# Four-tile branch groups in the TensorE loops of both aggregation phases, and the end of the second phase's loop

A Trainium2 kernel in raw Bass, reviewed for correctness before it was run.

## The reference

~~~python
import numpy as np
import jax
import jax.numpy as jnp
def _softmax(x, axis=-1):
    return jax.nn.softmax(x, axis=axis)
def _gelu(x):
    return jax.nn.gelu(x, approximate=True)
def _silu(x):
    return jax.nn.silu(x)
def _sigmoid(x):
    return jax.nn.sigmoid(x)
def _layernorm(x, axis=-1, eps=1e-05):
    m = jnp.mean(x, axis=axis, keepdims=True)
    v = jnp.var(x, axis=axis, keepdims=True)
    return (x - m) / jnp.sqrt(v + eps)
def _scatter_add(tgt, idx, src, axis=0):
    return tgt.at[idx].add(src)
def _segment_sum(src, seg, n):
    return jax.ops.segment_sum(src, seg, n)
kernel_name = 'mk_gnn_ffn_d1_gnn_r16_c94e8f'
def setup_inputs(seed: int=0):
    np.random.seed(seed)
    _w = jnp.asarray
    def _rec_inputs():
        import jax
        import jax.numpy as jnp
        _gk = jax.random.key(seed)
        x = -0.000364 + 1 * jax.random.normal(jax.random.fold_in(_gk, 1), (3125, 768), jnp.float32)
        src = jax.random.randint(jax.random.fold_in(_gk, 2), (50000,), 0, 3125, jnp.int32)
        dst = jax.random.randint(jax.random.fold_in(_gk, 3), (50000,), 0, 3125, jnp.int32)
        _o = jnp.argsort(dst, stable=True)
        src = src[_o]
        dst = dst[_o]
        return (x, src, dst)
    x, src, dst = _rec_inputs()
    def _L0_gnn_setup():
        import jax, jax.numpy as jnp
        import numpy as np
        N = 1250
        E_RAND = 20000
        NEG_SLOPE = 0.2
        def gat_layer(x, W, a_src, a_dst, bias, src, dst, heads, out_c, concat):
            n = x.shape[0]
            h = (x @ W).reshape(n, heads, out_c)
            al_s = jnp.einsum('nhc,hc->nh', h, a_src)
            al_d = jnp.einsum('nhc,hc->nh', h, a_dst)
            e = jax.nn.leaky_relu(al_s[src] + al_d[dst], NEG_SLOPE)
            m = jax.ops.segment_max(e, dst, num_segments=n)
            ex = jnp.exp(e - m[dst])
            z = jax.ops.segment_sum(ex, dst, num_segments=n)
            alpha = ex / (z[dst] + 1e-16)
            msg = h[src] * alpha[:, :, None]
            out = jax.ops.segment_sum(msg, dst, num_segments=n)
            out = out.reshape(n, heads * out_c) if concat else out.mean(axis=1)
            return out + bias
        key = jax.random.key(seed)
        ks = jax.random.split(key, 10)
        x = jax.random.normal(ks[0], (N, 768), dtype=jnp.float32)
        src = jax.random.randint(ks[1], (E_RAND,), 0, N)
        dst = jax.random.randint(ks[2], (E_RAND,), 0, N)
        loop = jnp.arange(N)
        edge_index = jnp.stack([jnp.concatenate([src, loop]), jnp.concatenate([dst, loop])])
        s = 1.0 / np.sqrt(768.0)
        W1 = jax.random.normal(ks[3], (768, 768), dtype=jnp.float32) * s
        a_src1 = jax.random.normal(ks[4], (8, 96), dtype=jnp.float32) * 0.1
        a_dst1 = jax.random.normal(ks[5], (8, 96), dtype=jnp.float32) * 0.1
        b1 = jnp.zeros((768,), dtype=jnp.float32)
        W2 = jax.random.normal(ks[6], (768, 768), dtype=jnp.float32) * s
        a_src2 = jax.random.normal(ks[7], (1, 768), dtype=jnp.float32) * 0.1
        a_dst2 = jax.random.normal(ks[8], (1, 768), dtype=jnp.float32) * 0.1
        b2 = jnp.zeros((768,), dtype=jnp.float32)
        return {'x': x, 'edge_index': edge_index, 'W1': W1, 'a_src1': a_src1, 'a_dst1': a_dst1, 'b1': b1, 'W2': W2, 'a_src2': a_src2, 'a_dst2': a_dst2, 'b2': b2}
    _L0_gnn_all = _L0_gnn_setup()
    _L0_gnn_in = {k: v for k, v in _L0_gnn_all.items() if k in ('W1', 'a_src1', 'a_dst1', 'b1', 'W2', 'a_src2', 'a_dst2', 'b2')}
    del _L0_gnn_all
    def _L0_ffn_setup():
        import jax, jax.numpy as jnp
        import numpy as np
        B, T, C, H, E, TOPK, DR = (2, 128, 768, 192, 8, 2, 24)
        def _normalize(v, axis=-1, eps=1e-12):
            return v / jnp.maximum(jnp.linalg.norm(v, axis=axis, keepdims=True), eps)
        key = jax.random.key(seed)
        ks = jax.random.split(key, 16)
        std = 0.02
        n = lambda k, shape, s=std: (s * jax.random.normal(k, shape)).astype(jnp.float32)
        emb = jax.random.normal(ks[3], (E, DR), dtype=jnp.float32)
        emb = emb / (jnp.linalg.norm(emb, axis=-1, keepdims=True) + 1e-08)
        return {'x': jax.random.normal(ks[0], (B, T, C), dtype=jnp.float32), 'router_w': n(ks[1], (E, C)), 'probe_w': n(ks[2], (DR, C)), 'router_emb': emb, 'fatigue': jnp.zeros((E,), jnp.float32), 'energy': jnp.ones((E,), jnp.float32), 'w_fast1': n(ks[4], (E, C, H)), 'w_slow1': n(ks[5], (E, C, H)), 'h_fast1': n(ks[6], (E, C, H), 0.005), 'm_gate1': jax.random.uniform(ks[7], (E,), dtype=jnp.float32), 'b1': jnp.zeros((E, H), jnp.float32), 'w_fast2': n(ks[8], (E, H, C)), 'w_slow2': n(ks[9], (E, H, C)), 'h_fast2': n(ks[10], (E, H, C), 0.005), 'm_gate2': jax.random.uniform(ks[11], (E,), dtype=jnp.float32), 'b2': jnp.zeros((E, C), jnp.float32)}
    _L0_ffn_all = _L0_ffn_setup()
    _L0_ffn_in = {k: v for k, v in _L0_ffn_all.items() if k in ('router_w', 'probe_w', 'router_emb', 'fatigue', 'energy', 'w_fast1', 'w_slow1', 'h_fast1', 'm_gate1', 'b1', 'w_fast2', 'w_slow2', 'h_fast2', 'm_gate2', 'b2')}
    del _L0_ffn_all
    return {'x': x, 'src': src, 'dst': dst, 'L0_gnn_W1': _L0_gnn_in['W1'], 'L0_gnn_a_src1': _L0_gnn_in['a_src1'], 'L0_gnn_a_dst1': _L0_gnn_in['a_dst1'], 'L0_gnn_b1': _L0_gnn_in['b1'], 'L0_gnn_W2': _L0_gnn_in['W2'], 'L0_gnn_a_src2': _L0_gnn_in['a_src2'], 'L0_gnn_a_dst2': _L0_gnn_in['a_dst2'], 'L0_gnn_b2': _L0_gnn_in['b2'], 'L0_ffn_router_w': _L0_ffn_in['router_w'], 'L0_ffn_probe_w': _L0_ffn_in['probe_w'], 'L0_ffn_router_emb': _L0_ffn_in['router_emb'], 'L0_ffn_fatigue': _L0_ffn_in['fatigue'], 'L0_ffn_energy': _L0_ffn_in['energy'], 'L0_ffn_w_fast1': _L0_ffn_in['w_fast1'], 'L0_ffn_w_slow1': _L0_ffn_in['w_slow1'], 'L0_ffn_h_fast1': _L0_ffn_in['h_fast1'], 'L0_ffn_m_gate1': _L0_ffn_in['m_gate1'], 'L0_ffn_b1': _L0_ffn_in['b1'], 'L0_ffn_w_fast2': _L0_ffn_in['w_fast2'], 'L0_ffn_w_slow2': _L0_ffn_in['w_slow2'], 'L0_ffn_h_fast2': _L0_ffn_in['h_fast2'], 'L0_ffn_m_gate2': _L0_ffn_in['m_gate2'], 'L0_ffn_b2': _L0_ffn_in['b2']}
def reference(x, src, dst, L0_gnn_W1, L0_gnn_a_src1, L0_gnn_a_dst1, L0_gnn_b1, L0_gnn_W2, L0_gnn_a_src2, L0_gnn_a_dst2, L0_gnn_b2, L0_ffn_router_w, L0_ffn_probe_w, L0_ffn_router_emb, L0_ffn_fatigue, L0_ffn_energy, L0_ffn_w_fast1, L0_ffn_w_slow1, L0_ffn_h_fast1, L0_ffn_m_gate1, L0_ffn_b1, L0_ffn_w_fast2, L0_ffn_w_slow2, L0_ffn_h_fast2, L0_ffn_m_gate2, L0_ffn_b2):
    import jax
    import jax.numpy as jnp
    def _L0_gnn_ref(x, edge_index, W1, a_src1, a_dst1, b1, W2, a_src2, a_dst2, b2):
        import jax, jax.numpy as jnp
        import numpy as np
        N = 1250
        E_RAND = 20000
        NEG_SLOPE = 0.2
        def gat_layer(x, W, a_src, a_dst, bias, src, dst, heads, out_c, concat):
            n = x.shape[0]
            h = (x @ W).reshape(n, heads, out_c)
            al_s = jnp.einsum('nhc,hc->nh', h, a_src)
            al_d = jnp.einsum('nhc,hc->nh', h, a_dst)
            e = jax.nn.leaky_relu(al_s[src] + al_d[dst], NEG_SLOPE)
            m = jax.ops.segment_max(e, dst, num_segments=n)
            ex = jnp.exp(e - m[dst])
            z = jax.ops.segment_sum(ex, dst, num_segments=n)
            alpha = ex / (z[dst] + 1e-16)
            msg = h[src] * alpha[:, :, None]
            out = jax.ops.segment_sum(msg, dst, num_segments=n)
            out = out.reshape(n, heads * out_c) if concat else out.mean(axis=1)
            return out + bias
        src, dst = (edge_index[0], edge_index[1])
        h = gat_layer(x, W1, a_src1, a_dst1, b1, src, dst, heads=8, out_c=96, concat=True)
        h = jax.nn.elu(h)
        out = gat_layer(h, W2, a_src2, a_dst2, b2, src, dst, heads=1, out_c=768, concat=False)
        return out
    def _L0_ffn_ref(x, router_w, probe_w, router_emb, fatigue, energy, w_fast1, w_slow1, h_fast1, m_gate1, b1, w_fast2, w_slow2, h_fast2, m_gate2, b2):
        import jax, jax.numpy as jnp
        import numpy as np
        B, T, C, H, E, TOPK, DR = (2, 128, 768, 192, 8, 2, 24)
        def _normalize(v, axis=-1, eps=1e-12):
            return v / jnp.maximum(jnp.linalg.norm(v, axis=axis, keepdims=True), eps)
        Bd, Td, Cd = x.shape
        logits = jnp.einsum('btc,ec->bte', x, router_w)
        tok_proxy = x.mean(axis=-1, keepdims=True)
        router_gain = jnp.linalg.norm(router_emb, axis=-1)
        base_bias = 0.02 * tok_proxy
        gain_bias = 0.02 * tok_proxy * router_gain
        tok_unit = _normalize(jnp.einsum('btc,dc->btd', x, probe_w))
        align_bias = 0.02 * jnp.einsum('btd,ed->bte', tok_unit, _normalize(router_emb))
        logits = logits + base_bias + gain_bias + align_bias + 0.1 * energy - 0.1 * fatigue
        g, idx = jax.lax.top_k(logits, TOPK)
        gates = jax.nn.softmax(g, axis=-1)
        N = Bd * Td
        gates_full = jnp.zeros((N, E), x.dtype).at[jnp.arange(N)[:, None], idx.reshape(N, TOPK)].set(gates.reshape(N, TOPK))
        flat_x = x.reshape(N, Cd)
        def body(acc, p):
            wf1, ws1, hf1, mg1, bb1, wf2, ws2, hf2, mg2, bb2, ge = p
            W1 = wf1 + mg1 * ws1 + hf1
            h = jnp.square(jnp.maximum(flat_x @ W1 + bb1, 0.0))
            W2 = wf2 + mg2 * ws2 + hf2
            y = h @ W2 + bb2
            return (acc + ge[:, None] * y, None)
        out, _ = jax.lax.scan(body, jnp.zeros((N, Cd), x.dtype), (w_fast1, w_slow1, h_fast1, m_gate1, b1, w_fast2, w_slow2, h_fast2, m_gate2, b2, gates_full.T))
        return out.reshape(Bd, Td, Cd)
    edge_index = jnp.stack([src, dst])
    x = x + _L0_gnn_ref(_layernorm(x, axis=-1), edge_index, L0_gnn_W1, L0_gnn_a_src1, L0_gnn_a_dst1, L0_gnn_b1, L0_gnn_W2, L0_gnn_a_src2, L0_gnn_a_dst2, L0_gnn_b2)
    x = x + _L0_ffn_ref(_layernorm(x, axis=-1)[None], L0_ffn_router_w, L0_ffn_probe_w, L0_ffn_router_emb, L0_ffn_fatigue, L0_ffn_energy, L0_ffn_w_fast1, L0_ffn_w_slow1, L0_ffn_h_fast1, L0_ffn_m_gate1, L0_ffn_b1, L0_ffn_w_fast2, L0_ffn_w_slow2, L0_ffn_h_fast2, L0_ffn_m_gate2, L0_ffn_b2)[0]
    return x
_drawn_inputs = setup_inputs
def setup_inputs(seed=0):
    import zlib
    import numpy as np
    out = dict(_drawn_inputs(seed))
    spreads = {'L0_gnn_b1': (0.0, 0.1),
     'L0_gnn_b2': (0.0, 0.1),
     'L0_ffn_fatigue': (0.0, 0.49),
     'L0_ffn_energy': (1.0, 0.555),
     'L0_ffn_b1': (0.0, 0.382),
     'L0_ffn_b2': (0.0, 0.1)}
    factors = {'L0_gnn_a_dst2': 2.677, 'L0_ffn_probe_w': 6.951, 'L0_ffn_router_emb': 7.343}
    for name, (base, spread) in spreads.items():
        noise = np.random.default_rng([zlib.crc32(name.encode()), seed]).standard_normal(out[name].shape)
        drawn = base * np.exp(spread * noise) if base else spread * noise
        out[name] = jnp.asarray(drawn.astype(out[name].dtype))
    for name, factor in factors.items():
        out[name] = (out[name] * factor).astype(out[name].dtype)
    return out
~~~

## The kernel before

This version passed the check below.

Parts that the change does not touch are left out, as marked.

~~~python
import concourse.bass as bass
from concourse import mybir
from contextlib import ExitStack
P = 128
N, C, E = 3125, 768, 50000
NB = -(-N // P)
NP = NB * P
KC = C // P
NT = 392
EP = NT * P
RING = 14
UN = 14
BATCH = 7
AHEAD = 4
WIN = 64
WIN_BITS = 6
GUESS = 0x5f3759df
NW = NP // WIN
WPB = P // WIN
TURNS = NT // UN
PICKS = 6
LOOKS = 3
PER = PICKS // LOOKS
GATHERS = UN - PICKS
GT = 8
GROUPS = NT // GT
GPB = 4
LOOK_BLOCKS = GROUPS // GPB
FB = LOOK_BLOCKS + 5
GF = 4
FIRST_GROUPS = (LOOK_BLOCKS + 3) * GPB
LOOKED = FIRST_GROUPS * GF
PACE = 8
SCORES_FROM = 5
QUOTA = 3
ROW_GROUPS = ((0, 4), (4, 4), (8, 4), (12, 4), (16, 4), (20, 2), (22, 2), (24, 1))
LO = 2 * GPB
# ... lines 38 to 40 left out
US = 7
SCAN_AT = 8
STORES_BEFORE1 = 10
EARLY = 8
OPEN_AT1 = 15
HEADS = (8, 1)
ROW = 776
HALF = ROW // 2
HC = ROW // 8
CHUNK = C // 2
ZC = 8
NE, HID, DR = 8, 192, 24
EH = NE * HID
W1_UNITS = EH * KC // C
UNITS = W1_UNITS + 2 * NE
LATE = UNITS - EARLY
SB = 5
XB = 4
RB = 7
PLACES = 4
TOP = 2
HB = HID - P
TILES = (TOP * NP + NE * (P - 1)) // P
TU = 3
RW = NE + DR + NE + 1
NEG = -1e30
SLOPE = 0.2
LN_EPS = 1e-5
f32, i32, u32, u16, bf16 = mybir.dt.float32, mybir.dt.int32, mybir.dt.uint32, mybir.dt.uint16, mybir.dt.bfloat16
ALU = mybir.AluOpType
ACT = mybir.ActivationFunctionType
AX = mybir.AxisListType.X
# ... lines 73 to 88 left out
def gnn_ffn(nc, io, out):
    with ExitStack() as ctx:
        def sb(name, shape, dt=f32):
            return ctx.enter_context(nc.sbuf_tensor(name, shape, dt))
        part_sems, parts_run = [], [0]
        ids = sorted(nc.free_semaphores)
        def sem(name):
            half = len(ids) // 2
            assert len(part_sems) < half
            part_sems.append(nc.alloc_semaphore(name=name, num=ids[parts_run[0] % 2 * half + len(part_sems)]))
# ... lines 99 to 104 left out
        def dram(name, shape):
            return nc.dram_tensor(name, shape, f32).ap()
        score_tab = dram("score_tab", (NP, HEADS[0]))
        lo_rows = nc.dram_tensor("lo_rows", (EP,), bf16).ap()
# ... lines 109 to 133 left out
        def agg_part(n):
            agg_at[0] += n
            assert agg_at[0] <= 2 * ROW + 6 * C
            return work[:, agg_at[0] - n:agg_at[0]]
        onehot = agg_part(UN * WIN).rearrange("p (a n) -> p a n", a=UN)
        next_x = [agg_part(WIN) for _ in range(2)]
        zeros = agg_part(CHUNK + ZC)
        wgf = wg[:, :, :].rearrange("p k n -> p (k n)")
        hot_open = wgf[:, 0:NW * WIN]
        msg_rows = ([ring[:, k * ROW:(k + 1) * ROW] for k in range(7)] + [agg_part(ROW) for _ in range(4)]
                    + [wgf[:, NW * WIN:NW * WIN + ROW]])
        sg = tmp[0].rearrange("p (a n) -> p a n", a=AHEAD)
        iota_f = sb("iota_f", [P, P])
        ident = sb("ident", [P, P])
        bit_value = sb("bit_value", [1, UN])
        src_p = sb("src_p", [P, NT], i32)
        src_t = sb("src_t", [P, NT], i32)
# ... lines 151 to 157 left out
        open_tile = sb("open_tile", [P, 1], i32)
        dst_open = sb("dst_open", [P, NW])
        ex_open = sb("ex_open", [P, NW])
        open_bits = sb("open_bits", [1, TURNS], i32)
        first_idx = sb("first_idx", [P, NB], i32)
# ... lines 163 to 173 left out
        acc = ctx.enter_context(nc.psum_tensor("acc", [P, 4, 512], f32))
        tps = ctx.enter_context(nc.psum_tensor("tps", [P, 2, 512], f32))
        mps = ctx.enter_context(nc.psum_tensor("mps", [P, 2, 512], f32))
# ... lines 177 to 216 left out
        def attention_weights(st, l, k, j, w, vec, prod):
            H = HEADS[l]
# ... lines 219 to 225 left out
        KEPT = at[0]
        assert KEPT + 2 * C <= spare.shape[1]
        def setup():
            misc, made = sem("setup_in"), sem("setup_pool")
            with nc.Block() as block:
# ... lines 231 to 236 left out
                def _(pool):
                    st = Steps(pool, made)
                    nc.gpsimd.iota(iota_f[:, :], pattern=[[1, P]], base=0, channel_multiplier=0,
                                   allow_small_or_imprecise_dtypes=True)
                    for k in range(UN):
                        nc.gpsimd.memset(bit_value[:, k:k + 1], float(1 << k))
                    st.step(nc.gpsimd.memset(ident[:, :], 0.0))
                    nc.gpsimd.affine_select(out=ident[:, :], in_=ident[:, :], compare_op=ALU.not_equal, fill=1.0,
                                            base=0, pattern=[[-1, P]], channel_multiplier=1)
        def features():
            H = HEADS[0]
            L = "_f0"
# ... lines 249 to 265 left out
            LP = NT // 4
# ... lines 267 to 292 left out
            with nc.Block() as block:
# ... lines 294 to 329 left out
                def _(pool):
# ... lines 331 to 344 left out
                    pool.wait_ge(open_set, 1)
                    pool.indirect_dma_start(open_rows.bitcast(i32)[0:NW, :], None, io["dst_rows"],
                                            bass.IndirectOffsetOnAxis(ap=open_tile[0:NW, 0:1], axis=0)).then_inc(open_in, 16)
                @block.vector
                def _(dve):
                    st = Steps(dve, chain_v)
                    V = nc.vector
# ... lines 352 to 372 left out
                    def openings():
# ... lines 374 to 383 left out
                        V.tensor_scalar(below, below, pcol, None, ALU.is_lt)
                        st.step(V.tensor_tensor(more.rearrange("a (t k) -> a t k", k=UN), more.rearrange("a (t k) -> a t k", k=UN),
                                                bit_value[:, :].unsqueeze(1).to_broadcast([1, TURNS, UN]), ALU.mult))
                        V.tensor_reduce(before, below, AX, ALU.add)
                        st.step(V.tensor_reduce(row_scan[0:1, 0, 0:TURNS], more.rearrange("a (t k) -> a t k", k=UN), AX, ALU.add))
                        V.tensor_scalar(win_dst, pcol, float(WIN), None, ALU.mult)
                        V.tensor_copy(open_bits[:, :], row_scan[0:1, 0, 0:TURNS])
# ... lines 391 to 425 left out
                    for b in range(NB):
# ... lines 427 to 457 left out
                        if b == 14:
                            dve.wait_ge(open_in, 16)
                            st.step(V.tensor_copy(open_f[0:NW, :], open_rows.bitcast(i32)[0:NW, :]))
                            st.step(V.tensor_scalar(open_f[0:NW, :], open_f[0:NW, :], win_dst[0:NW, :], None, ALU.subtract))
                            dve.sem_inc(open_set, 1)
                        if b == 20:
                            dve.wait_ge(open_ps, 1)
                            st.step(V.tensor_copy(dst_open[:, :], index_ps[:, 0:NW]))
                    shifts(NB - 1)
                    for g in range(NB // SB):
# ... lines 468 to 472 left out
                def _(pe):
# ... lines 474 to 506 left out
                    for b in range(NB):
# ... lines 508 to 515 left out
                        if b == 16:
                            pe.wait_ge(row_copied, 1)
                            pe.wait_ge(open_set, 2)
                            nc.tensor.transpose(index_ps[:, 0:NW], open_f[0:NW, :], ident[0:NW, 0:NW]).then_inc(open_ps, 1)
                        for n in range(chunks(b - 1), chunks(b)):
                            node_scores(n // KC, n % KC)
# ... lines 522 to 561 left out
        def features_next():
            H = HEADS[0]
            L = "_f1"
# ... lines 565 to 582 left out
            with nc.Block() as block:
# ... lines 584 to 614 left out
                def _(dve):
                    st = Steps(dve, chain_v)
                    V = nc.vector
# ... lines 618 to 706 left out
        def products_scores_first():
            H = HEADS[0]
            L = "_p"
# ... lines 710 to 722 left out
            EW = NT * 8
# ... lines 724 to 728 left out
            W = H * NB
# ... lines 730 to 736 left out
            R = NT // 4
# ... lines 738 to 740 left out
            with nc.Block() as block:
# ... lines 742 to 851 left out
                def _(act):
# ... lines 853 to 873 left out
                    def picks(first):
                        for half in range(0, GPB, 2):
                            for turn in range(half, half + 2):
                                G = first + turn
# ... lines 878 to 881 left out
                            for turn in range(half, half + 2):
                                G = first + turn
# ... lines 884 to 909 left out
                def _(dve):
                    st = Steps(dve, chain_v)
                    V = nc.vector
# ... lines 913 to 982 left out
        def products_scores():
            L = "_q"
# ... lines 985 to 1016 left out
            R = NT // 4
            rows = spot_r(4 * P).rearrange("p (c n) -> p c n", c=4)
            look = (tps, mps)
            with nc.Block() as block:
                @block.gpsimd
                def _(pool):
# ... lines 1023 to 1032 left out
                    for j in range(LATE + 1):
# ... lines 1034 to 1039 left out
                        if j == OPEN_AT1:
                            pool.wait_ge(ex_st, 16)
                            pool.indirect_dma_start(open_rows[0:NW, :], None, edge_ex[1].rearrange("(t q) h -> t (q h)", q=P),
                                                    bass.IndirectOffsetOnAxis(ap=open_tile[0:NW, 0:1], axis=0)).then_inc(open_in, 16)
                @block.sync
                def _(sp):
# ... lines 1046 to 1093 left out
                def _(pe):
# ... lines 1095 to 1129 left out
                    def openings_out():
                        pe.wait_ge(open_in, 16)
                        nc.tensor.transpose(tps[:, 1, 0:NW], open_rows[0:NW, :], ident[0:NW, 0:NW]).then_inc(open_ps, 1)
                    steps = {(LOOK_BLOCKS1, 0): lambda: carry_out(0, dst_s[:, NT - 1:NT]),
                             (LOOK_BLOCKS1, 1): lambda: carry_back(0, 2),
# ... lines 1135 to 1150 left out
                def _(act):
# ... lines 1152 to 1176 left out
                    for b in range(NB):
# ... lines 1178 to 1189 left out
                        if b == LOOK_BLOCKS1 + 6:
                            act.wait_ge(open_ps, 1)
                            nc.scalar.activation(ex_open[:, :], tps[:, 1, 0:NW], ACT.Copy).then_inc(exT_ready, 1)
                    assert j == LATE
                    for sl in range(2):
                        act.wait_ge(st_out[sl], 16 + 16 * (NB // 2 + 1 - sl))
                @block.vector
                def _(dve):
                    st = Steps(dve, chain_v)
                    V = nc.vector
# ... lines 1200 to 1261 left out
        def aggregate():
            H = HEADS[0]
            L = "_a0"
# ... lines 1265 to 1269 left out
            ex = values(1, H)
            ex_ps = [mps[:, h, 0:UN * H].rearrange("p (t h) -> p t h", h=H) for h in range(2)]
            iota_ps = tps[:, 1, 0:WIN]
            rows = msg_rows + [edges[:, j * ROW:(j + 1) * ROW] for j in range(RING - len(msg_rows))]
            hot_x = hot_open.rearrange("p (b n) -> p b n", b=NW)
            with nc.Block() as block:
                @block.gpsimd
                def _(pool):
                    nc.gpsimd.memset(zeros, 0.0).then_inc(zero_set, 1)
                    for t in range(NT):
                        k = t % UN
                        if t >= UN:
                            pool.wait_ge(tile_mm, t - UN + 2)
                        pool.indirect_dma_start(rows[k], None, feat_tab[0],
                                                bass.IndirectOffsetOnAxis(ap=src_t[:, t:t + 1], axis=0)).then_inc(row_in[k], 16)
                @block.vector
                def _(dve):
                    V = nc.vector
                    near = iota_ps.unsqueeze(1)
                    def hots(i, j):
                        first = i * UN + j * BATCH
                        if i > 0:
                            dve.wait_ge(batch_mm, i * 2 + j)
# ... lines 1293 to 1295 left out
                    def weights(i):
                        if i >= 2:
                            dve.wait_ge(msg_ready, (i - 1) * UN)
                        V.tensor_copy(ex_ps[i % 2], ex[:, i * UN:(i + 1) * UN, :]).then_inc(ex_set, 1)
                    def messages(i, j):
                        if j == 0:
# ... lines 1302 to 1311 left out
                    weights(0)
                    V.tensor_tensor(hot_x, near.to_broadcast([P, NW, WIN]),
                                    dst_open[:, :].unsqueeze(2).to_broadcast([P, NW, WIN]), ALU.is_equal).then_inc(table_ready, 1)
                    for i in range(TURNS):
                        for j in range(2):
                            if i > 0:
                                hots(i, j)
                            if j == 1 and i < TURNS - 1:
                                weights(i + 1)
                            messages(i, j)
                @block.tensor
                def _(pe):
                    def sums(hot, k, bank, start):
                        row = rows[k]
                        for c in range(WPB):
                            m = nc.tensor.matmul(acc[c * WIN:(c + 1) * WIN, bank, 0:HALF], hot, row[:, c * HALF:(c + 1) * HALF],
                                                 start=start, stop=True, skip_group_check=True)
                            if c == 0 and not start and k % BATCH == 0:
                                m.then_inc(batch_mm, 1)
                        return m
                    def added(i, k, bank):
                        if k % BATCH == 0:
                            pe.wait_ge(hot_ready, i * 2 + (k // BATCH + 1))
                        pe.wait_ge(msg_ready, i * UN + (k + 1))
                        sums(onehot[:, k, :], k, bank, False).then_inc(tile_mm, 1)
                    def opened(b, k, bank):
                        pe.wait_ge(open_ready, b)
                        pe.wait_ge(flushed, b)
                        sums(next_x[bank], k, bank, True).then_inc(open_mm, 1)
                    pe.wait_ge(zero_set, 1)
                    for c in range(WPB):
                        m = nc.tensor.matmul(acc[c * WIN:(c + 1) * WIN, 0, 0:HALF], zeros[:, 0:WIN], zeros[:, 0:HALF], start=True, stop=True,
                                             skip_group_check=True)
                    m.then_inc(open_mm, 1)
                    bits_reg = [pe.alloc_register("bits0")]
                    regs = [pe.alloc_register(f"open0_{j}") for j in range(3)]
                    bank_reg = pe.alloc_register("bank0")
                    pe.reg_mov(bank_reg, 0)
                    def single(i, k, b0, b1):
                        bank = pe.snap(bank_reg, min_val=0, max_val=1)
                        with pe.If(bank > 0):
                            added(i, k, 1)
                        with pe.Else():
                            added(i, k, 0)
                        with pe.If(b1 > b0):
                            with pe.Fori(b0 + 1, b1 + 1) as b:
                                pe.reg_mov(bank_reg, b & 1)
                                bank = pe.snap(bank_reg, min_val=0, max_val=1)
                                with pe.If(bank > 0):
                                    opened(b, k, 1)
                                with pe.Else():
                                    opened(b, k, 0)
                    with pe.Fori(0, TURNS) as i:
                        pe.load(bits_reg, open_bits[0:1, ds(i, 1)])
                        bits = pe.snap(bits_reg[0], min_val=0, max_val=(1 << UN) - 1)
                        for k in range(0, UN, 2):
                            with pe.If((bits & (3 << k)) > 0):
                                pe.load(regs, pair_ends[0:1, ds(i * (UN * 4) + k * 4, 3)])
                                b0, b1, b2 = [pe.snap(r, min_val=0, max_val=NW - 1) for r in regs]
                                single(i, k, b0, b1)
                                single(i, k + 1, b1, b2)
                            with pe.Else():
                                bank = pe.snap(bank_reg, min_val=0, max_val=1)
                                with pe.If(bank > 0):
                                    added(i, k, 1)
                                    added(i, k + 1, 1)
                                with pe.Else():
                                    added(i, k, 0)
                                    added(i, k + 1, 0)
                    nc.tensor.matmul(tps[0:32, 0, 0:1], iota_f[:, 0:32], iota_f[:, 0:1], start=True, stop=True,
                                     skip_group_check=True).then_inc(open_mm, 1)
                @block.scalar
                def _(act):
                    def next_hot(q):
                        if q < NW:
                            if q >= 3:
                                act.wait_ge(open_mm, q - 1)
                            nc.scalar.activation(next_x[q % 2], hot_open[:, q * WIN:(q + 1) * WIN], ACT.Copy).then_inc(open_ready, 1)
                    act.sem_inc(flushed, 1)
                    act.wait_ge(table_ready, 1)
                    next_hot(1)
                    next_hot(2)
                    for b in range(NB):
                        if b >= 2:
                            act.wait_ge(st_out[b % 2], b // 2 * 16)
                        for w in range(WPB):
                            q = b * WPB + w
                            act.wait_ge(open_mm, q + 2)
                            for c in range(WPB):
                                ins = nc.scalar.activation(raw[b % 2][w * WIN:(w + 1) * WIN, c * HALF:(c + 1) * HALF],
                                                           acc[c * WIN:(c + 1) * WIN, q % 2, 0:HALF], ACT.Copy)
                            ins.then_inc(flushed, 1)
                            next_hot(q + 3)
                        act.wait_ge(flushed, (b + 1) * WPB + 1)
                        act.dma_start(agg_raw[b * P:(b + 1) * P, :], raw[b % 2]).then_inc(st_out[b % 2], 16)
                    for j in range(2):
                        act.wait_ge(st_out[j], 16 * ((NB + 1 - j) // 2))
        def aggregate_rows():
            L = "_a1"
            row_in = [sem(f"row_in{k}" + L) for k in range(RING)]
            hot_ready, open_ready, tile_mm, open_mm, ones_set, table_ready = (
                sem(n + L) for n in ("hot_ready", "open_hot", "tile_mm", "open_mm", "ones", "tile_table"))
            flushed, zero_set, batch_mm, apart = (sem(n + L) for n in ("flushed", "zero_set", "batch_mm", "apart"))
            chain_v, bias_in, norm_ready = (sem(n + L) for n in ("dve", "bias_in", "norm_ready"))
            x_in = [sem(f"x_in{j}" + L) for j in range(XB)]
            norm_st, out_st = sem("norm_st" + L), [sem(f"out_st{j}" + L) for j in range(2)]
            x_used, row_ready, xT_ps, xT_ready, lg_ps, lg_ready = (
                sem(n + L) for n in ("x_used", "row", "xT_ps", "xT_ready", "lg_ps", "lg_ready"))
            const_in, emb_ready, k_ps, k_ready = (sem(n + L) for n in ("const_in", "emb_ready", "k_ps", "k_ready"))
            guess = open_tile[:, :]
            neg_dst, neg_ex = big[:, 0:NT], big[:, NT:2 * NT]
            gaps = [big[:, 2 * NT + j * BATCH * WIN:2 * NT + (j + 1) * BATCH * WIN].rearrange("p (t n) -> p t n", t=BATCH)
                    for j in range(2)]
            bias_ps, row_ps = acc[:, 2:4, 0:C // 2], mps[:, :, 0:C // 2]
            at = [0]
            def spot(n):
                at[0] += n
                assert at[0] <= edges.shape[1]
                return edges[:, at[0] - n:at[0]]
            ex, bias = spot(NT), spot(C)
            xs = [spot(C) for _ in range(XB)]
            part = spot(1)
            rows = msg_rows + [spot(ROW) for _ in range(RING - len(msg_rows))]
            assert at[0] <= 2 * NT * 8
# ... lines 1436 to 1443 left out
            with nc.Block() as block:
                @block.gpsimd
                def _(pool):
                    nc.gpsimd.memset(zeros, 0.0).then_inc(zero_set, 1)
                    pool.wait_ge(ones_set, 1)
                    for t in range(NT):
                        k = t % UN
                        if t >= UN:
                            pool.wait_ge(tile_mm, t - UN + 2)
                        pool.indirect_dma_start(rows[k][:, 0:C], None, feat_tab[1],
                                                bass.IndirectOffsetOnAxis(ap=src_t[:, t:t + 1], axis=0)).then_inc(row_in[k], 16)
# ... lines 1455 to 1483 left out
                def _(dve):
                    V = nc.vector
# ... lines 1486 to 1492 left out
                    ins.then_inc(ones_set, 1)
                    V.memset(xT_flat, 0.0).then_inc(xT_ready, 4)
                    V.memset(nr, 0.0).then_inc(norm_ready, 2)
                    dve.sem_inc(lg_ready, 6)
                    def next_hot(q):
                        if q < NW:
                            if q >= 3:
                                dve.wait_ge(open_mm, q - 1)
# ... lines 1501 to 1534 left out
                    def turned(b):
                        dve.wait_ge(xT_ps, b + 2)
                        V.tensor_copy(xT_flat.rearrange("p (a n) -> p a n", a=2), tps[:, :, 0:3 * P]).then_inc(xT_ready, 2)
                    def logits_out(b):
                        dve.wait_ge(lg_ps, b + 3)
                        V.tensor_copy(logits[:, b, :], lg_place).then_inc(lg_ready, 2)
                    def summed(b):
                        x, r, z, s = xs[b % XB], raw[b % 2], raw[b % 2][:, C:C + 1], mid_stats[:, b, :]
# ... lines 1543 to 1587 left out
                def _(pe):
                    def sums(hot, k, bank, start):
                        row = rows[k]
                        for c in range(WPB):
                            n = CHUNK + ZC if c == WPB - 1 else CHUNK
                            m = nc.tensor.matmul(acc[c * WIN:(c + 1) * WIN, bank, 0:n], hot, row[:, c * CHUNK:c * CHUNK + n],
                                                 start=start, stop=True, skip_group_check=True)
                            if c == 0 and not start and k % BATCH == 0:
# ... lines 1596 to 1599 left out
                        m = nc.tensor.matmul(acc[c * WIN:(c + 1) * WIN, 0, 0:CHUNK + ZC], zeros[:, 0:WIN], zeros, start=True, stop=True,
                                             skip_group_check=True)
                    m.then_inc(open_mm, 1)
                    pe.wait_ge(emb_ready, 1)
                    nc.tensor.transpose(emb_ps[0:DR, :], emb8[0:NE, :], ident[0:NE, 0:NE]).then_inc(k_ps, 1)
                    pe.wait_ge(emb_ready, 2)
                    for k in range(KC):
                        m = nc.tensor.matmul(probe_ps[:, k * NE:(k + 1) * NE], probe[0:DR, k * P:(k + 1) * P], embT[0:DR, :],
                                             start=True, stop=True)
                    m.then_inc(k_ps, 1)
                    pe.wait_ge(k_ready, 1)
                    def router(q):
                        pe.wait_ge(xT_ready, q)
                        pe.wait_ge(lg_ready, q)
                        for k in range(KC):
                            m = nc.tensor.matmul(lg_place, xTs[:, k, :], rw[:, k, :], start=(k == 0), stop=(k == KC - 1))
                        m.then_inc(lg_ps, 1)
                    def transposes(q):
                        pe.wait_ge(norm_ready, q)
                        for k in range(KC):
                            m = nc.tensor.transpose(tps[:, k // 3, (k % 3) * P:(k % 3 + 1) * P], nr[:, k * P:(k + 1) * P], ident[:, :])
                        m.then_inc(xT_ps, 1)
                    bits_reg = [pe.alloc_register("bits1")]
                    regs = [pe.alloc_register(f"open1_{j}") for j in range(3)]
                    bank_reg = pe.alloc_register("bank1")
                    pe.reg_mov(bank_reg, 0)
                    def added(i, k, bank):
                        if k % BATCH == 0:
                            pe.wait_ge(hot_ready, i * 2 + (k // BATCH + 1))
                        pe.wait_ge(row_in[k], i * 16 + 16)
                        sums(onehot[:, k, :], k, bank, False).then_inc(tile_mm, 1)
                    def opened(b, k, bank):
                        pe.wait_ge(open_ready, b)
                        pe.wait_ge(flushed, b)
                        sums(next_x[bank], k, bank, True).then_inc(open_mm, 1)
                        if bank == 0:
                            router(b)
                            transposes(b)
                    def single(i, k, b0, b1):
                        bank = pe.snap(bank_reg, min_val=0, max_val=1)
                        with pe.If(bank > 0):
                            added(i, k, 1)
                        with pe.Else():
                            added(i, k, 0)
                        with pe.If(b1 > b0):
                            with pe.Fori(b0 + 1, b1 + 1) as b:
                                pe.reg_mov(bank_reg, b & 1)
                                bank = pe.snap(bank_reg, min_val=0, max_val=1)
                                with pe.If(bank > 0):
                                    opened(b, k, 1)
                                with pe.Else():
                                    opened(b, k, 0)
                    with pe.Fori(0, TURNS) as i:
                        pe.load(bits_reg, open_bits[0:1, ds(i, 1)])
                        bits = pe.snap(bits_reg[0], min_val=0, max_val=(1 << UN) - 1)
                        for k in range(0, UN, 2):
                            with pe.If((bits & (3 << k)) > 0):
                                pe.load(regs, pair_ends[0:1, ds(i * (UN * 4) + k * 4, 3)])
                                b0, b1, b2 = [pe.snap(r, min_val=0, max_val=NW - 1) for r in regs]
                                single(i, k, b0, b1)
                                single(i, k + 1, b1, b2)
                            with pe.Else():
                                bank = pe.snap(bank_reg, min_val=0, max_val=1)
                                with pe.If(bank > 0):
                                    added(i, k, 1)
                                    added(i, k + 1, 1)
                                with pe.Else():
                                    added(i, k, 0)
                                    added(i, k + 1, 0)
                    pe.wait_ge(xT_ready, NW)
                    pe.wait_ge(lg_ready, NW)
                    nc.tensor.matmul(tps[0:32, 1, 400:401], iota_f[:, 0:32], iota_f[:, 0:1], start=True, stop=True,
                                     skip_group_check=True).then_inc(open_mm, 1)
                    router(NW)
                    transposes(NW)
                    router(NW + 2)
                    transposes(NW + 2)
                    router(NW + 4)
                @block.scalar
                def _(act):
                    act.wait_ge(table_ready, 1)
                    for i in range(TURNS):
                        for j in range(2):
                            n, first = i * 2 + j, i * UN + j * BATCH
                            if n > 0:
                                act.wait_ge(hot_ready, n)
                            for k in range(BATCH):
                                ins = nc.scalar.activation(gaps[j][:, k, :], iota_f[:, 0:WIN], ACT.Abs,
                                                           bias=neg_dst[:, first + k:first + k + 1])
                            ins.then_inc(apart, 1)
                            act.wait_ge(apart, n + 1)
                            if i > 0:
                                act.wait_ge(batch_mm, n)
                            for k in range(BATCH):
                                ins = nc.scalar.activation(onehot[:, j * BATCH + k, :], gaps[j][:, k, :], ACT.Relu,
                                                           bias=ex[:, first + k:first + k + 1],
                                                           scale=neg_ex[:, first + k:first + k + 1])
                            ins.then_inc(hot_ready, 1)
        slots = wgf[:, 0:3 * TILES].rearrange("p (c t) -> p c t", c=3)
        b1_all = wgf[:, 200:200 + EH]
        def route():
            L = "_r"
            unit_in, chain_v = sem("unit_in" + L), sem("dve" + L)
            g_sq, g_rt, g_d, g_e, sel_ready, rank_ps = (sem(n + L) for n in ("g_sq", "g_rt", "g_d", "g_e", "sel", "rank_ps"))
            tri_set, tick_p, b1_in, place_ready, place_used = (sem(n + L) for n in ("tri_set", "tick_p", "b1_in", "place", "place_used"))
            def cutter(of):
                at = [0]
                def spot(n):
                    at[0] += n
                    assert at[0] <= of.shape[1], (at[0], of.shape)
                    return of[:, at[0] - n:at[0]]
                return spot
            spot = cutter(edges[:, 0:4 * NT * 8 - NE * C])
            v3 = [spot(NB * NE).rearrange("p (b n) -> p b n", b=NB) for _ in range(5)]
            v1 = [spot(NB) for _ in range(5)]
            idx = spot(NB * NE).bitcast(u32).rearrange("p (b n) -> p b n", b=NB)
            nine = spot(4 * NE)
            token, gate = spot(NB), [spot(NB) for _ in range(TOP)]
            slot_lo, slot_hi = ([spot(NB) for _ in range(TOP)] for _ in range(2))
            sqp = spot(NB * DR).rearrange("p (b n) -> p b n", b=NB)
            xs = cutter(work)
            tri, ones = xs(P), xs(P)
            hot_lo, hot_hi = [xs(P) for _ in range(PLACES)], [xs(2 * TILES) for _ in range(PLACES)]
            texp, tcmp = xs(TILES + 1), xs(TILES * NE)
            slots_ps = tps[:, 0, 0:2 * TILES]
            with nc.Block() as block:
# ... lines 1726 to 1762 left out
                def _(dve):
                    st = Steps(dve, chain_v)
                    V = nc.vector
# ... lines 1766 to 1842 left out
        def experts():
            L = "_e"
            xT_ps, xT_ready, h_ps, h_used, hid_ready, hT_ps, hT_ready, y_ps, y_ready = (
                sem(n + L) for n in ("xT_ps", "xT_ready", "h_ps", "h_used", "hid", "hT_ps", "hT_ready", "y_ps", "y_ready"))
            x_in = [sem(f"x_in{k}" + L) for k in range(TU)]
            y_st = [[sem(f"y_st{c}{k}" + L) for k in range(TU)] for c in range(2)]
            chain_v, tick_v, y_free = sem("dve" + L), sem("tick_v" + L), sem("y_free" + L)
            W = HID + 1
# ... lines 1851 to 1861 left out
            with nc.Block() as block:
                @block.gpsimd
                def _(pool):
                    pool.sem_inc(xT_ps, TU)
                    pool.sem_inc(y_free, TU)
                    def gather(t):
                        pool.indirect_dma_start(x_rows[t % TU], None, mid_norm,
                                                bass.IndirectOffsetOnAxis(ap=slots[:, 0, t:t + 1].bitcast(i32), axis=0)
                                                ).then_inc(x_in[t % TU], 16)
                    def added(t):
                        pool.wait_ge(y_ready, t + TU + 1)
                        for c in range(2):
# ... lines 1874 to 1882 left out
                    for t in range(TILES):
# ... lines 1884 to 1886 left out
                        if t > 0:
                            added(t - 1)
                    added(TILES - 1)
                    for c in range(2):
                        for k in range(TU):
                            pool.wait_ge(y_st[c][k], n_turns * 16)
                @block.tensor
                def _(pe):
                    regs = [pe.alloc_register(f"tile_exp{k}") for k in range(TU + 1)]
                    def transposes(t, k, turn):
                        pe.wait_ge(x_in[k], turn * 16 + 16)
                        pe.wait_ge(xT_ready, t + 1)
                        for c in range(KC):
                            m = nc.tensor.transpose(tps[:, c // 3, (c % 3) * P:(c % 3 + 1) * P],
                                                    x_rows[k][:, c * P:(c + 1) * P], ident[:, :])
                        m.then_inc(xT_ps, 1)
                    def hidden(t, k, e):
                        pe.wait_ge(xT_ready, t + 2)
                        pe.wait_ge(h_used, t + 1)
                        for c in range(KC):
# ... lines 1907 to 1923 left out
                    def exps(i):
                        pe.load(regs, tile_exp[0:1, ds(i * TU, TU + 1)])
                        return [pe.snap(r, min_val=0, max_val=NE - 1) for r in regs]
                    def turn(i, first=False, last=False):
                        before, *e = exps(i)
# ... lines 1929 to 1948 left out
                def _(act):
                    act.sem_inc(xT_ready, 1)
                    act.sem_inc(hT_ready, 1)
                    act.sem_inc(y_ready, TU)
                    def features_out(t, k):
                        act.wait_ge(xT_ps, t + (TU + 1))
                        nc.scalar.activation(xTs[k].rearrange("p (a k) n -> p a (k n)", a=2), tps[:, :, 0:3 * P],
                                             ACT.Copy).then_inc(xT_ready, 1)
                    features_out(0, 0)
                    def results_out(i, k):
# ... lines 1959 to 1981 left out
                def _(dve):
                    V = nc.vector
# ... lines 1984 to 1986 left out
                    with dve.Fori(0, n_turns) as i:
                        st.loop(i, 2 * TU)
                        dve.load(regs, tile_exp[0:1, ds(i * TU + 1, TU)])
                        e = [dve.snap(r, min_val=0, max_val=NE - 1) for r in regs]
                        for k in range(TU):
                            t = i * TU + k
# ... lines 1993 to 2010 left out
INPUTS = dict(x="x", W0="L0_gnn_W1", a_src0="L0_gnn_a_src1", a_dst0="L0_gnn_a_dst1", b1g="L0_gnn_b1",
              W1="L0_gnn_W2", a_src1="L0_gnn_a_src2", a_dst1="L0_gnn_a_dst2", b2g="L0_gnn_b2",
              emb="L0_ffn_router_emb", probe_w="L0_ffn_probe_w", fatigue="L0_ffn_fatigue", energy="L0_ffn_energy")
def kernel(**inputs):
# ... lines 2015 to 2026 left out
    arrays["src_rows"] = np.ascontiguousarray(
        src.reshape(P, TURNS, UN)[:, :, 0:PICKS].transpose(2, 1, 0)).reshape(PICKS, TURNS * P)
    arrays["src_low"] = np.ascontiguousarray(src.reshape(P, NT).T).reshape(NT // 4, 4 * P)
    arrays["src_t"] = np.ascontiguousarray(src.reshape(NT, P).T)
# ... lines 2031 to 2050 left out
    io = {k: nc.dram_tensor("in_" + k, a.shape, mybir.dt.from_np(a.dtype), kind="ExternalInput").ap()
          for k, a in arrays.items()}
    out = [nc.dram_tensor(f"out_rows{c}", (NP + P, C // 2), f32, kind="ExternalOutput").ap() for c in range(2)]
# ... lines 2054 to 2057 left out
~~~

## The change

The TensorE loops of `aggregate` and `aggregate_rows` tested the open bits once per pair of tiles. They now test four tiles with one mask, `bits & (15 << k)`, and run the four accumulations straight through when no window opens among them; only a group with an opening falls back to the pair test, and the last two of the 14 tiles stay a pair. A shared helper `inside(k, n)` holds the straight-line body. In the second phase the final marker matmul follows the loop directly, and `router(NW)` does the waiting on `xT_ready` and `lg_ready`.

~~~diff
--- before.py
+++ after.py
@@ -1363,22 +1363,31 @@
                                     opened(b, k, 0)
                     with pe.Fori(0, TURNS) as i:
                         pe.load(bits_reg, open_bits[0:1, ds(i, 1)])
                         bits = pe.snap(bits_reg[0], min_val=0, max_val=(1 << UN) - 1)
-                        for k in range(0, UN, 2):
+                        def pair(k):
                             with pe.If((bits & (3 << k)) > 0):
                                 pe.load(regs, pair_ends[0:1, ds(i * (UN * 4) + k * 4, 3)])
                                 b0, b1, b2 = [pe.snap(r, min_val=0, max_val=NW - 1) for r in regs]
                                 single(i, k, b0, b1)
                                 single(i, k + 1, b1, b2)
                             with pe.Else():
-                                bank = pe.snap(bank_reg, min_val=0, max_val=1)
-                                with pe.If(bank > 0):
-                                    added(i, k, 1)
-                                    added(i, k + 1, 1)
-                                with pe.Else():
-                                    added(i, k, 0)
-                                    added(i, k + 1, 0)
+                                inside(k, 2)
+                        def inside(k, n):
+                            bank = pe.snap(bank_reg, min_val=0, max_val=1)
+                            with pe.If(bank > 0):
+                                for t in range(k, k + n):
+                                    added(i, t, 1)
+                            with pe.Else():
+                                for t in range(k, k + n):
+                                    added(i, t, 0)
+                        for k in range(0, UN - 2, 4):
+                            with pe.If((bits & (15 << k)) > 0):
+                                pair(k)
+                                pair(k + 2)
+                            with pe.Else():
+                                inside(k, 4)
+                        pair(UN - 2)
                     nc.tensor.matmul(tps[0:32, 0, 0:1], iota_f[:, 0:32], iota_f[:, 0:1], start=True, stop=True,
                                      skip_group_check=True).then_inc(open_mm, 1)
                 @block.scalar
                 def _(act):
@@ -1651,24 +1660,31 @@
                                     opened(b, k, 0)
                     with pe.Fori(0, TURNS) as i:
                         pe.load(bits_reg, open_bits[0:1, ds(i, 1)])
                         bits = pe.snap(bits_reg[0], min_val=0, max_val=(1 << UN) - 1)
-                        for k in range(0, UN, 2):
+                        def pair(k):
                             with pe.If((bits & (3 << k)) > 0):
                                 pe.load(regs, pair_ends[0:1, ds(i * (UN * 4) + k * 4, 3)])
                                 b0, b1, b2 = [pe.snap(r, min_val=0, max_val=NW - 1) for r in regs]
                                 single(i, k, b0, b1)
                                 single(i, k + 1, b1, b2)
                             with pe.Else():
-                                bank = pe.snap(bank_reg, min_val=0, max_val=1)
-                                with pe.If(bank > 0):
-                                    added(i, k, 1)
-                                    added(i, k + 1, 1)
-                                with pe.Else():
-                                    added(i, k, 0)
-                                    added(i, k + 1, 0)
-                    pe.wait_ge(xT_ready, NW)
-                    pe.wait_ge(lg_ready, NW)
+                                inside(k, 2)
+                        def inside(k, n):
+                            bank = pe.snap(bank_reg, min_val=0, max_val=1)
+                            with pe.If(bank > 0):
+                                for t in range(k, k + n):
+                                    added(i, t, 1)
+                            with pe.Else():
+                                for t in range(k, k + n):
+                                    added(i, t, 0)
+                        for k in range(0, UN - 2, 4):
+                            with pe.If((bits & (15 << k)) > 0):
+                                pair(k)
+                                pair(k + 2)
+                            with pe.Else():
+                                inside(k, 4)
+                        pair(UN - 2)
                     nc.tensor.matmul(tps[0:32, 1, 400:401], iota_f[:, 0:32], iota_f[:, 0:1], start=True, stop=True,
                                      skip_group_check=True).then_inc(open_mm, 1)
                     router(NW)
                     transposes(NW)
~~~

## The check

The check is the build for the chip, then a run in the instruction-level simulator with its race detector on. The run must end, and the outputs must be finite and agree with the reference within bounds. The ways it can end:

A. it passes
B. a data race: two accesses to the same memory (SBUF, PSUM or DRAM) that nothing orders, a PSUM bank conflict among them
C. a semaphore race: a wait that different increments can meet, or an increment or clear that is not ordered with a wait and can change what the wait sees
D. deadlock or hang: instructions wait on each other for ever, whether the build finds the cycle, the simulator stops, or the run times out
E. NaN or inf turns up in an output or on the way
F. wrong values: finite, but they differ from the reference by more than the check allows
G. a read of memory that was never written or still holds another tile's data, or an access out of bounds
H. the build refuses the kernel: no space, an operand or instruction that the hardware rules do not allow, or a check of the builder such as low-precision accumulation
I. the chip stops the program with an error

## The review, before the run

**Grouping.** `UN` is 14, so `range(0, UN - 2, 4)` gives k = 0, 4, 8, and `pair(UN - 2)` covers 12 and 13. Every tile is run once, in order, on every path. The quad masks reach at most `15 << 8`, below the `1 << UN` bound. A clear quad mask means neither pair has an opening, so `bank_reg` cannot change inside `inside(k, 4)` and one snap suffices. `pair` calls `inside`, which is defined before any call runs. Safe.

**Counts in the loop.** `added` still waits `hot_ready` at k = 0 and k = 7; k = 7 is now the last tile of the second quad. `batch_mm` still rises twice a turn and `tile_mm` once a tile. Gathers (`tile_mm, t - UN + 2`) and one-hots (`batch_mm`) see the same sequence. Safe.

**Registers and nesting.** There is one more `If` level and no new long-lived register. Code grows, but the same constructs built before. Small risk.

**First phase tail.** The marker writes `tps[0:32, 0, 0:1]`, while VectorE reads `iota_ps` in bank 1. The banks differ and this part is unchanged.

**Second phase tail.** Two waits are gone:
`pe.wait_ge(xT_ready, NW)` and `pe.wait_ge(lg_ready, NW)`.
The next instruction is the marker matmul into `tps[0:32, 1, 400:401]`. VectorE reads that bank in `turned`: `tps[:, :, 0:3 * P]`. Columns 400 and 0:384 do not overlap, but bank and partitions 0–31 do. The Trainium skill's PSUM page says a TensorE write and a VectorE access to one bank and quadrant collide even at different addresses, with no hardware arbitration.

Numbers: NB = 25 and NW = 50.
- `xT_ready` starts at 4 and gains 2 per `turned(b)`, so the value 50 means `turned(22)` is done.
- `turned(22)` waits `xT_ps` 24, which `transposes(48)` raises inside `opened(48)`.
- `lg_ready` starts at 6, so 50 means `logits_out(21)` is done. That read follows `router(48)`.

The old waits therefore covered the last two reads outstanding when the loop ends. `router(NW)` makes the same waits, but only after the marker has been issued.

Can another chain order them? After `opened(48)` TensorE passes only `opened(49)`. That needs `open_ready` 49 and `flushed` 49. If `flushed` starts at 1 as in the first phase, 49 means window 47 has been copied out. The remaining `added` calls wait on ScalarE one-hots and gathers, which carry nothing from `turned(22)`.

So the order holds only if VectorE runs `turned(22)` before it flushes window 47. That loop is not shown. The natural place is later: the `opened(48)` that releases the flush of window 47 increments `open_mm` before it issues `router(48)` and `transposes(48)`. The flush is thus available first and the transposed block afterwards. The old code only forced `turned(22)` before the flush of window 49.

The place of `lg_place` is hidden. All eight banks are taken by `acc`, `tps` and `mps`, and the `lg_ready` handshake fits a place in `tps`. If it covers column 400 of bank 1, the marker also overwrites unread logits.

**In the steady state** each `transposes(q)` follows `router(q)` and its waits, so `tps` is read out before it is written again. The marker is the only TensorE write to `tps` in the loop or tail without that guard.

**Deadlock.** Removing these two waits cannot add one. The marker still brings `open_mm` to 51, which the flush of window 49 should need.

**Numerics and uninitialised reads.** Summation order and operands are unchanged.

The least trusted place is the marker matmul against `turned(22)` on `tps` bank 1.

A 17%, B 70%, C 3%, D 3%, E 1%, F 2%, G 1%, H 2%, I 1%

Forecast: B

## The result

The version failed with a data race.

~~~text
PsumBankConflict: PSUM bank conflict (core 0): PE WRITE(tps) and the earlier DVE READ(tps) both use PSUM bank 5, partitions 0-31, and nothing orders them: the earlier instruction is DVE instruction #2341 and engine PE is only synchronized with DVE instructions through #2337. Two engines may not access one 2048-byte PSUM bank within the same 32-partition quadrant at the same time, reads included and whether or not their bytes overlap (here partitions 0-127 on DVE and 0-31 on PE): the bank is one single-ported RAM per partition and the hardware does not arbitrate. On trn2 the NEFF runs to completion and NRT reports TRAINIUM_NC_ERROR_TYPE_PSUM_COLLISION (NRT_EXEC_COMPLETED_WITH_ERR, code 1004), a colliding read can return corrupted data and a colliding Activation or DVE write is mostly dropped; measured for every pairing of a PE write, an Activation read or write and a DVE read or write in one block, clean across quadrants and across banks. Order the two with a semaphore wait, or put them on different banks. (neuron-cc's scheduler fences such pairs, in a pass concourse does not run; Tile serializes the accesses to each PSUM bank.)
Prior Instruction I-13792 : DVE TensorCopy out=[dt.float32@big_set+17415:[[19200, 128], [1, 768]]] in=[dt.float32@tps_set:[[1024, 128], [512, 2], [1, 384]]]  update:S[xT_ready_a1]+=2
Current Instruction I-15376 :  PE Matmult out=[dt.float32@tps_set+912:[[1024, 32], [1, 1]]] in=[dt.float32@iota_f_set:[[128, 128], [1, 1]], dt.float32@iota_f_set:[[128, 128], [1, 32]]] start_tensor_calc=True stop_tensor_calc=True tile_size=(128, 32) tile_position=(0, 0)  update:S[open_mm_a1]++1
~~~

## The repair

A later version passed the same check. Against the failing version:

~~~diff
--- before.py
+++ after.py
@@ -1678,18 +1678,20 @@
                                 for t in range(k, k + n):
                                     added(i, t, 0)
                         for k in range(0, UN - 2, 4):
                             with pe.If((bits & (15 << k)) > 0):
                                 pair(k)
                                 pair(k + 2)
                             with pe.Else():
                                 inside(k, 4)
                         pair(UN - 2)
+                    pe.wait_ge(xT_ready, NW)
+                    pe.wait_ge(lg_ready, NW)
                     nc.tensor.matmul(tps[0:32, 1, 400:401], iota_f[:, 0:32], iota_f[:, 0:1], start=True, stop=True,
                                      skip_group_check=True).then_inc(open_mm, 1)
                     router(NW)
                     transposes(NW)
                     router(NW + 2)
                     transposes(NW + 2)
                     router(NW + 4)
                 @block.scalar
                 def _(act):
~~~

## Why

**The fault.** The change rewrote the end of the second phase's TensorE loop. Along with the grouping it removed two lines:
`pe.wait_ge(xT_ready, NW)`
`pe.wait_ge(lg_ready, NW)`
The next instruction is the marker matmul into `tps[0:32, 1, 400:401]`, which now runs with nothing between it and the loop.

**Which read it meets.** The PE write in the message is at `tps_set+912`, which is 512 + 400, so it is the marker. `acc` has four banks and `tps` follows it, which fits bank 5 for the second half of `tps`. The DVE read is a `TensorCopy` over `[512, 2], [1, 384]` that adds 2 to `xT_ready`. That is the copy in `turned`, from `tps[:, :, 0:3 * P]`.

**Which trip.** NB is 25 and NW is 50.
- `opened` calls `router(b)` and `transposes(b)` for even b, 2 to 48. That is 24 increments of `xT_ps`.
- `turned(b)` waits `xT_ps` b + 2, so `turned(22)` waits 24 and follows `transposes(48)`. `turned(23)` needs `transposes(NW)`, which comes after the marker.
- `xT_ready` starts at 4 and gains 2 per call. The wait in `router(48)` covers `turned(21)`, since 4 + 2·22 = 48. The value 50 is reached by `turned(22)`.

So `turned(22)` is the only copy of this shape that can be outstanding at the marker. After `router(48)`, TensorE has no wait on `xT_ready` before the marker. It does wait on `norm_ready` in `transposes(48)`, on `open_ready` and `flushed` in `opened(49)`, and on the one-hots and gathers of the remaining tiles. The tool shows that all these together reach DVE #2337, four short of #2341.

`router(NW)` contains the same two waits, but it is issued after the marker. It protects its own matmuls and `transposes(NW)`, not the marker.

The columns do not overlap: 400 against 0 to 383. The bank and partitions 0–31 are shared, and that is the conflict reported.

**The repair.** It puts back the same two waits directly before the marker and changes nothing else. `xT_ready` at 50 means that the copy in `turned(22)` has completed, so the named pair is ordered. This is a cure: the wait is on the semaphore that the read itself raises. The repeated waits inside `router(NW)` are then already met.

**What has nothing to do with it.** `pair`, `inside`, the mask `bits & (15 << k)` and the last `pair(UN - 2)` stay in both phases of the version that passed. The first phase's marker writes bank 0 of `tps` and was not changed.

**Not settled.** The tool names only the `xT_ready` pair. The `lg_ready` wait at 50 covers `logits_out(21)`, since 6 + 2·22 = 50. The address of `lg_place` is left out, so it is open whether that wait is needed too. Each wait without the other was not run. The VectorE order of `turned(22)` against the flushes is also left out; the only evidence on it is the tool's #2337.

## On a chip

It could do harm on a chip. The Trainium skill's PSUM page reports that a TensorE write and a VectorE read in one bank and quadrant, disjoint columns included, raise `PSUM_COLLISION`, end the run with status 1004 and can corrupt the read, which here would spoil the transposed block that `router(NW)` uses. Nothing shown settles whether the two instructions would in fact meet in time.

## The review in hindsight

The review named the cause, the instruction pair and the letter. The deciding step was to treat the two removed waits as ordering for the marker and not as duplicates of those in `router(NW)`: "`router(NW)` makes the same waits, but only after the marker has been issued."

It also counted which read was open: `xT_ready` 50 means `turned(22)`. It did not write out that the wait in `router(48)` reaches only 48. It applied the bank and quadrant rule in place of column overlap, which would have cleared columns 400 and 0:384.

It also looked for another chain, through `flushed` 49 in `opened(49)`. The VectorE loop is left out, so it argued from the order in which TensorE makes the work available and kept 17% for a pass. The tool's "only synchronized with DVE instructions through #2337" agrees with that reading.

The remark that the marker might overwrite unread logits was conditional on the place of `lg_place`; the run neither confirms nor refutes it.

## What to carry to other kernels

When a change drops a wait because a later call repeats it, list every instruction between the old place and the new one and ask what each touches. A small marker matmul, issued only for its semaphore increment, still writes a PSUM bank and needs the same guard as real work there. Compare by bank and 32-partition quadrant, since disjoint columns do not help. Count the semaphore value to see exactly which read the last remaining wait covers.
